# A change to a kernel

A Trainium2 kernel in raw Bass. Each change is traced through the code before it is run; then its result is given, and at the end why.

## The inputs

From the reference program:

~~~python
kernel_name = 'mk_xattn_ffn_d4_seqx_r8_7ae67a'
~~~

The reference program's inputs, by name, type and shape:

~~~text
x: float32 [8, 256, 128]
ctx_1024: float32 [8, 256, 128]
fside_BxSxS2_0: float32 [8, 256, 256]
mask_BxSxS2_bk0: bool [8, 256, 256]
mask_Bx1xSxS2_ik1: int32 [8, 1, 256, 256]
mask_Bx1xSxS2_if1: int32 [8, 1, 256, 256]
L0_xattn_position_bias: float32 [16, 256, 256]
L0_xattn_Wq: float32 [1024, 128]
L0_xattn_Wk: float32 [1024, 128]
L0_xattn_Wv: float32 [1024, 128]
L0_xattn_Wo: float32 [128, 1024]
L0_ffn_keys: float32 [16, 128]
L0_ffn_w1: float32 [16, 512, 128]
L0_ffn_b1: float32 [16, 512]
L0_ffn_w2: float32 [16, 128, 512]
L0_ffn_b2: float32 [16, 128]
L0_ffn_rw: float32 [16, 128]
L0_ffn_rb: float32 [16]
L1_xattn_Wq: float32 [128, 128]
L1_xattn_bq: float32 [128]
L1_xattn_Wk: float32 [128, 128]
L1_xattn_bk: float32 [128]
L1_xattn_Wv: float32 [128, 128]
L1_xattn_bv: float32 [128]
L1_xattn_Wo: float32 [128, 128]
L1_xattn_bo: float32 [128]
L1_ffn_gate_w: float32 [8, 128]
L1_ffn_lb_bias: float32 [8]
L1_ffn_expert_gate_w: float32 [8, 64, 128]
L1_ffn_expert_up_w: float32 [8, 64, 128]
L1_ffn_expert_down_w: float32 [8, 128, 64]
L1_ffn_shared_gate_w: float32 [128, 128]
L1_ffn_shared_up_w: float32 [128, 128]
L1_ffn_shared_down_w: float32 [128, 128]
L2_ffn_gate_w: float32 [16, 128]
L2_ffn_w1: float32 [16, 64, 128]
L2_ffn_w2: float32 [16, 128, 64]
L2_ffn_sfc1: float32 [256, 128]
L2_ffn_sfc2: float32 [256, 128]
L2_ffn_sfc3: float32 [128, 256]
L3_xattn_Wq: float32 [128, 128]
L3_xattn_bq: float32 [128]
L3_xattn_Wk: float32 [128, 128]
L3_xattn_bk: float32 [128]
L3_xattn_Wv: float32 [128, 128]
L3_xattn_bv: float32 [128]
L3_xattn_Wo: float32 [128, 128]
L3_xattn_bo: float32 [128]
L3_ffn_fast_b: float32 [16, 16]
L3_ffn_w_fc: float32 [512, 128]
L3_ffn_w_proj: float32 [128, 512]
L3_ffn_u: float32 [512, 16]
L3_ffn_v: float32 [16, 128]
L3_ffn_gate: float32 []
~~~

## The kernel

This version passes the check below. Parts that the changes do not touch are left out, as marked.

~~~python
# ... lines 1 to 4 stand in the diff
F32 = mybir.dt.float32
F16 = mybir.dt.float16
BF16 = mybir.dt.bfloat16
I32 = mybir.dt.int32
U32 = mybir.dt.uint32
U8 = mybir.dt.uint8
ALU = mybir.AluOpType
ACT = mybir.ActivationFunctionType
AX = mybir.AxisListType
P = 128
B = 8
S = 256
SB = S // P
D = 128
TILES = B * SB
CHUNK = 512
CT = CHUNK // P
CHUNKS = B * S // CHUNK
H = 16
HG = 4
GROUPS = H // HG
DH0 = 64
DH = D // H
PAIRS = H // 2
# ... lines 29 to 31 left out
EMAX = 16
# ... lines 33 to 35 left out
LIFT = 10 * float(np.log(2.0))
EPS = 1e-5
ROUND = 1.5 * 2.0 ** 23
def shape_constants():
    pos = np.arange(S, dtype=np.float64)
    base = (np.arange(0, DH, 2) + 0.4 * DH) / (1.4 * DH)
    scale = base[None, :] ** (pos / 512.0)[:, None]
    freq = 1.0 / 10000.0 ** (np.arange(DH // 2) / (DH // 2))
    angle = pos[:, None] * freq[None, :]
    gamma = 1.0 - np.exp(np.linspace(np.log(1 / 32), np.log(1 / 512), H))
    sign = np.tile([-1.0, 1.0], DH // 2)
    turn = []
    for s, g in ((scale, gamma[None, :] ** pos[:, None]), (1 / scale, gamma[None, :] ** -pos[:, None])):
        for f in (np.cos(angle), np.sin(angle)):
            row = np.repeat(f * s, 2, axis=-1)
            if f[0, 0] == 0.0:
                row = row * sign
            turn.append((g[:, :, None] * row[:, None, :]).reshape(S, D))
    turn = np.stack(turn).reshape(4, SB, P, D).transpose(2, 0, 1, 3)
# ... lines 55 to 62 stand in the diff
    drop = np.broadcast_to(drop[:, :, None], (P, HG, P))
    at = np.broadcast_to(np.arange(EMAX, dtype=float), (P, EMAX))
    return {
        "c_eye": np.eye(P), "c_turn": turn, "c_split": split, "c_causal": causal, "c_own": own,
        "c_block": block, "c_expert": expert.astype(float), "c_at": at,
        "c_drop": drop,
    }
class Chain:
    def __init__(self, eng, sem):
        self.eng, self.sem, self.base, self.n = eng, sem, 0, 0
    def step(self, ins):
        ins.then_inc(self.sem, 1)
        self.n += 1
        return self
    def settle(self):
        self.eng.wait_ge(self.sem, self.base + self.n)
    def turn(self, i, per):
        self.start, self.per = self.base + self.n, per
        self.base, self.n = i * per + self.start, 0
    def turned(self, turns):
        assert self.n == self.per, (self.n, self.per)
        self.base, self.n = self.start + turns * self.per, 0
def wait(eng, sem, value):
    if isinstance(value, int) and value <= 0:
        return
    eng.wait_ge(sem, value)
def wait_alone(eng, sem, value, step):
    eng.wait_ge(sem, value)
    eng.sem_inc(step, 1)
class Seq:
    def __init__(self, i, p):
        self.i, self.p, self.b = i, p, i * 2 + p
    def move(self, n):
        return Seq(self.i + (self.p + n) // 2, (self.p + n) % 2) if n else self
def build(nc, io, out, upto=99):
    ctx = ExitStack()
# ... lines 99 to 105 stand in the diff
        def take(shape, dt=F32):
            n = int(np.prod(shape))
            words = -(-n * mybir.dt.size(dt) // 32) * 8
            assert top[0] + words <= width, (top[0], words)
            flat = sbuf[:, top[0]:top[0] + words]
            top[0] += words
            flat = (flat if dt == F32 else flat.bitcast(dt))[:, 0:n]
            if len(shape) == 2:
                flat = flat.rearrange("p (a b) -> p a b", b=shape[1])
            if len(shape) == 3:
                flat = flat.rearrange("p (a b c) -> p a b c", b=shape[1], c=shape[2])
            return flat
        x = take([TILES, D])
        xn_t = take([B * S])
        eye = take([P])
        eye16 = take([P], BF16)
        ones = take([P])
        drop = take([HG, P], BF16)
        split = take([2])
        half = take([TILES])
        phases = top[0]
        drop32 = take([HG, P])
        top[0] = 36800
        far = {}
        for name, shape in (
            ("keys_t", [EMAX]), ("rw_t", [EMAX]), ("rb", [EMAX]), ("b2", [D]), ("at", [EMAX]),
            ("wq1", [HG, P]), ("wk1", [HG, P]), ("wv1", [D]), ("wo1", [D]), ("bq1", [HG]), ("bk1", [HG]),
            ("bv1", [D]), ("bo1", [D]),
            ("gate1", [E1]), ("lb1", [E1]), ("wg1", [5, P]), ("wu1", [5, P]), ("wd1", [5, D]), ("expert", [EMAX // 2, P]),
            ("gate2", [E2]), ("wg2", [10, P]), ("wu2", [2, P]), ("wd2", [10, D]),
# ... lines 136 to 142 stand in the diff
        const_in = sem("const_in")
        far_in = sem("far_in")
        w0_in = sem("w0_in")
        biast_in = [sem(f"biast_in{g}") for g in range(GROUPS)]
        biasq_in = [sem(f"biasq_in{g}") for g in range(GROUPS)]
        eyes_ready = sem("eyes_ready")
        sp_step = sem("sp_step")
        far_loads = [0]
        FAR_LOADS = len(far)
        x_done = sem("x_done")
        x_steps = [0]
        nonlocal_x = [0]
        programs = {"sync": [], "gpsimd": [], "scalar": [], "vector": [], "tensor": []}
        dve_chain = sem("dve_chain")
        chains = {}
        def dve(eng):
            if "v" not in chains:
                chains["v"] = Chain(eng, dve_chain)
            return chains["v"]
        def start_sync(sp):
            sp.dma_start(x, io["x"]).then_inc(x_in, 16)
            sp.dma_start(eye, io["c_eye"]).then_inc(const_in, 16)
            sp.dma_start(split, io["c_split"]).then_inc(const_in, 16)
            sp.dma_start(drop32, io["c_drop"]).then_inc(const_in, 16)
        def start_vector(v):
# ... lines 168 to 171 left out
            v.tensor_copy(eye16, eye).then_inc(eyes_ready, 1)
        programs["sync"].append(start_sync)
        programs["vector"].append(start_vector)
        def far_sync(sp):
            wait(sp, x_done, nonlocal_x[0])
            for name, tile in far.items():
                src = io[name]
                rows = src.shape[0]
                if name in ("rb", "lb1"):
                    src = src.partition_broadcast(P) if len(src.shape) == 1 else src.to_broadcast(list(tile.shape))
                    rows = P
                sp.dma_start(tile[0:rows], src).then_inc(far_in, 16)
# ... lines 184 to 198 left out
        xn = take([TILES, D])
# ... lines 200 to 222 left out
        def norm(kind, need_t=True):
# ... lines 224 to 226 left out
            def vector(v):
                c = dve(v)
                v.wait_ge(x_in, 16)
                wait(v, x_done, at_x)
                if n == 0:
                    v.memset(half, -0.5).then_inc(nrm_dve, 1)
# ... lines 233 to 238 left out
                v.tensor_scalar(var, mv[:, :, 1], EPS, None, ALU.add).then_inc(nrm_dve, 1)
# ... lines 240 to 245 left out
            def pool(g):
                g.wait_ge(nrm_dve, n + 2)
                g.tensor_tensor(rstd, var, half, ALU.pow).then_inc(nrm_rstd, 1)
# ... lines 249 to 258 left out
            def scalar(act):
                for k in range(CHUNKS):
                    act.wait_ge(nrm_turned, CHUNKS * nt + k + 1)
                    act.activation(xn_t[:, k * CHUNK:(k + 1) * CHUNK], bank[k % 2][:, :], ACT.Copy).then_inc(nrm_xt, 1)
# ... lines 263 to 270 left out
        def gate(layer):
            E = (E0, E1, E2)[layer]
# ... lines 273 to 287 left out
            def vector(v):
                c = dve(v)
                if layer == 0:
# ... lines 291 to 294 left out
                    v.wait_ge(g_psum, base["psum"] + 1)
# ... lines 296 to 299 left out
                got = bank[2][:, 0:TILES * E].rearrange("p (t e) -> p t e", e=E)
                v.wait_ge(g_psum, base["psum"] + (1 if layer else 2))
# ... lines 302 to 304 left out
                elif layer == 1:
                    c.step(v.tensor_tensor(L, got, far["lb1"].unsqueeze(1).to_broadcast([P, TILES, E]), ALU.add))
                    c.settle()
                    v.tensor_scalar(hit[:, :, 0:E], L, -1.0, None, ALU.mult).then_inc(g_val, 1)
# ... lines 309 to 334 left out
                G, C, Hh, Hw = gates[:, :, 0:E], chosen[:, :, 0:E], hit[:, :, 0:E], hitw[:, :, 0:E]
                slots = far["at"][:, 0:E].unsqueeze(1).to_broadcast([P, TILES, E])
                for k in range(K):
                    first = k == 0
# ... lines 339 to 345 left out
                if layer == 1:
                    v.tensor_reduce(sums[:, 0:E], G.rearrange("p t e -> p e t"), AX.X, ALU.add)
                    v.tensor_reduce(sums[:, E:2 * E], C.rearrange("p t e -> p e t"), AX.X, ALU.add).then_inc(g_ready, 2)
                    v.wait_ge(g_psum, base["psum"] + 2)
# ... lines 350 to 358 left out
                if layer == 0:
                    for k in range(CHUNKS):
                        v.wait_ge(g_psum, base["psum"] + 3 + k)
                        xs = x[:, CT * k:CT * k + CT, :]
                        v.tensor_tensor(xs, xs, bank[k][:, :].rearrange("p (t d) -> p t d", d=D), ALU.add)\
                         .then_inc(x_done, 1)
            def scalar(act):
# ... lines 366 to 370 left out
                for k in range(CHUNKS):
                    act.wait_ge(g_turned, base["turned"] + k + 1)
                    act.activation(gates_t[0:E, k * CHUNK:(k + 1) * CHUNK], bank[4 + k][0:E, :], ACT.Copy)\
                       .then_inc(g_t, 1)
            def tensor(pe):
# ... lines 376 to 386 left out
                pe.wait_ge(g_ready, base["ready"] + (2 if layer == 1 else 1))
# ... lines 388 to 396 left out
                if layer == 0:
                    for k in range(CHUNKS):
                        pe.wait_ge(g_t, base["turned"] + k + 1)
# ... lines 400 to 408 left out
        SCORES_AHEAD = 7
        MIX_BEHIND = 3
        PROJECT_AT = {12: list(range(12)), 5: [1, 3, 5, 7, 11]}
        OUT_AT = {12: [3, 4, 6, 7, 8], 5: [3, 4]}
        MASKS_AT = [1, 13]
        def plan(first, last, jobs):
            project_at, out_at = PROJECT_AT[jobs], OUT_AT[jobs]
            for n in range(H):
                g, j = divmod(n, HG)
                ahead = divmod(n + SCORES_AHEAD, H)
# ... lines 419 to 462 left out
        def walk(eng, steps, jobs, chain=None):
# ... lines 464 to 478 left out
        def attention(layer, need_t):
            wide = layer == 0
            masked = layer < 3
# ... lines 482 to 504 left out
            x0 = x_steps[0]
# ... lines 506 to 530 left out
            else:
# ... lines 532 to 534 left out
                spread = take([2, S], F16)
# ... lines 536 to 550 left out
            VS = hd + 2
            val = [take([SB, 2, H * VS], F16) for _ in range(2)]
            OT = PAIRS // 2 if wide else 1
            S_BANK, W_BANK, O_BANK, PR, TR = (0, 1), (2, 3), (4, 5), 6, 7
            JOBS = 12 if wide else 5
            QK_JOBS = 8 if wide else 4
# ... lines 557 to 638 left out
            def pool(g):
                if wide:
                    for k in range(GROUPS):
                        g.dma_start(bias_q[:, HG * k:HG * k + HG, :], io["bias0_q"][:, HG * k:HG * k + HG, :])\
                         .then_inc(biasq_in[k], 16)
                else:
                    g.wait_ge(x_done, x0)
                for p in range(2):
                    if not wide:
                        g.memset(qs[p], 0.0)
                    g.memset(val[p], 0.0).then_inc(s["vready"], 1)
                g.wait_ge(s["vready"], 2)
                for p in range(2):
                    g.memset(val[p][:, :, 0, :].rearrange("p t (h c) -> p t h c", c=VS)[:, :, :, hd:hd + 1], 1.0)\
                     .then_inc(s["vready"], 1)
                def split_(g_, q, k, _):
                    g_.wait_ge(s["evacuated"], q.b * JOBS + k + 1)
                    to, _ = part_tiles(q, k)
                    g_.tensor_tensor(to[1], like(x32[:, k % 2, :], to[1]), to[0], ALU.subtract).then_inc(s["halved"], 1)
                def weigh(g_, q, g, j):
                    g_.wait_ge(s["exps"], head(q, g, j) * 2 + 2)
                    g_.tensor_tensor(p_low[:, j, :], exps[:, j, :], p_high[:, j, :], ALU.subtract)\
                      .then_inc(s["probs"], 1)
                steps = {"weigh": weigh}
                if wide:
                    steps["split"] = split_
                walk(g, steps, JOBS)
            def tensor(pe):
# ... lines 667 to 697 left out
                def scores(pe, q, g, j):
                    n = head(q, g, j)
                    wait(pe, s["maxed"], n - 1)
                    if g == 0 and j == 0:
                        if wide:
                            pe.wait_ge(s["evacuated"], q.b * JOBS + QK_JOBS)
                        else:
                            pe.wait_ge(s["halved"], q.b * JOBS + QK_JOBS + AHEAD)
                        if masked:
                            pe.wait_ge(s["masks"], q.b * 2 + 1)
                    sc = bank[S_BANK[j % 2]]
                    if wide:
                        if isinstance(q.b, int) and q.b == 0 and j == 0:
                            pe.wait_ge(biasq_in[g], 16)
                        r, t = 64 * (j % 2), 2 * g + j // 2
                        pe.matmul(sc[:, :], eye16, bias_q[:, HG * g + j, :], start=True, stop=False, skip_group_check=True)
                        pe.matmul(sc[:, :], eye16, add_q[q.p], start=False, stop=False, skip_group_check=True)
                        for m in range(SB):
                            last = pe.matmul(sc[:, m * S:(m + 1) * S], qh[q.p][r:r + DH0, t, m * P:(m + 1) * P],
                                             kh[q.p][r:r + DH0, t, :], start=False, stop=m == 1, skip_group_check=True)
                    else:
                        if masked:
                            pe.matmul(sc[:, :], eye16, add_q[q.p], start=True, stop=False, skip_group_check=True)
                        for m in range(SB):
                            last = pe.matmul(sc[:, m * S:(m + 1) * S], qs[q.p][:, g, j, m * P:(m + 1) * P],
                                             ks[q.p][:, g, :], start=not masked, stop=True,
                                             skip_group_check=masked)
                    last.then_inc(s["scored"], 1)
# ... lines 726 to 761 left out
                def mix(pe, q, g, j):
                    n = head(q, g, j)
                    pe.wait_ge(s["probs"], n + 1)
                    h = HG * g + j
                    if h == 0:
                        pe.wait_ge(s["halved"], q.b * JOBS + JOBS + AHEAD)
                    if wide:
                        if j % 2 == 0:
                            wait(pe, s["gathered"], q.b * PAIRS + h // 2 - 1)
                        o, first, base = bank[O_BANK[(h // 2) % 2]], j % 2 == 0, (j % 2) * SB
                    else:
                        if h == 0:
                            wait(pe, s["gathered"], q.b)
                        o, first, base = bank[O_BANK[q.p]], h == 0, 0
                    vh, vl = (val[q.p][:, :, k, h * VS:(h + 1) * VS] for k in range(2))
                    for m in range(SB):
                        at = (base + m) * VS if wide else (m * H + h) * VS
                        for t in range(SB):
                            keys = slice(t * S + m * P, t * S + (m + 1) * P)
                            for k, (a, b_) in enumerate(((p_high, vh), (p_high, vl), (p_low, vh))):
                                last = pe.matmul(o[:, at:at + VS], a[:, j, keys], b_[:, t, :],
                                                 start=first and m == 0 and t == 0 and k == 0, stop=t == 1 and k == 2,
                                                 skip_group_check=True)
                    last.then_inc(s["mixed"], 1)
# ... lines 786 to 810 left out
            def scalar(act):
# ... lines 812 to 814 left out
                def project(act, q, k, _):
# ... lines 816 to 819 left out
                    if wide or k >= QK_JOBS:
# ... lines 821 to 825 left out
                        scale = DH0 ** -0.5 if wide and k < QK_JOBS // 2 else 1.0
                        to, src = part_tiles(q, k)
# ... lines 828 to 844 left out
                def weigh(act, q, g, j):
# ... lines 846 to 848 left out
                    src = biased[:, j % 2, :] if masked else bank[W_BANK[j % 2]][:, :]
# ... lines 850 to 859 left out
            def vector(v):
# ... lines 861 to 869 left out
                def masks(v, q, k, _):
# ... lines 871 to 878 left out
                    else:
                        v.wait_ge(mask_in[q.p], q.i * 64 + 64)
                        wait(v, s["masks"], q.b * 2 + k)
                        if k == 0:
                            wait(v, s["scored"], q.b * H - H)
# ... lines 884 to 886 left out
                def split_(v, q, k, _):
# ... lines 888 to 893 left out
                    if k == 0:
                        wait(v, s["vready"], 2)
                    kind, pair = divmod(k, 2)
                    c.step(v.tensor_copy(high[:, n, :], x32[:, n, :])).settle()
                    if k == 0:
                        wait(v, s["weighed"], q.b * H - H)
# ... lines 900 to 902 left out
                    if kind == 0:
                        c.step(last).settle()
                        for j in range(HG):
                            rows = slice(j * P // HG, (j + 1) * P // HG)
                            last = v.tensor_copy(qs[q.p][rows, 2 * pair:2 * pair + 2, j, :], spread[rows])
                    last.then_inc(s["halved"], 1)
                def scores(v, q, g, j):
                    v.wait_ge(s["scored"], head(q, g, j) + 1)
                    v.tensor_reduce(row_max[:, g % 2, :, j], bank[S_BANK[j % 2]][:, :].rearrange("p (m c) -> p m c", c=S),
                                    AX.X, ALU.max).then_inc(s["maxed"], 1)
                def cut(v, q, g, _):
                    v.wait_ge(s["maxed"], group(q, g) * HG + HG)
                    if not (isinstance(q.b, int) and q.b == g == 0):
                        v.wait_ge(s["turned"], 1 + (tr_job("maxima", q, g - 1) if g else tr_job("maxima", q.move(-1), GROUPS - 1)))
# ... lines 917 to 921 left out
                def weigh(v, q, g, j):
# ... lines 923 to 926 left out
                    wait(v, s["exps"], n * 2 - 2)
                    if not wide and g == 0 and j == 0:
                        v.wait_ge(s["masks"], q.b * 2 + 2)
                    if wide:
                        if isinstance(q.b, int) and q.b == 0 and j == 0:
                            v.wait_ge(biast_in[g], 16)
                        add = bias_t[:, HG * g + j, :]
                    else:
                        add = add_t[q.p]
                    v.tensor_tensor(biased[:, j % 2, :], bank[W_BANK[j % 2]][:, :], add, ALU.add).then_inc(s["biased"], 1)
                def mix(v, q, g, j):
                    if not wide or j % 2 == 0:
                        return
                    pair = 2 * g + j // 2
                    v.wait_ge(s["mixed"], head(q, g, j) + 1)
                    o = bank[O_BANK[pair % 2]]
                    o = o[:, 0:2 * SB * VS].rearrange("p (j m c) -> p j m c", j=2, c=VS)
                    rd = rden[:, pair % 2]
                    wait(v, s["gathered"], q.b * PAIRS + pair - 1)
                    c.step(v.tensor_scalar(rd, o[:, :, :, hd], 1 / BIG, None, ALU.max)).settle()
                    c.step(v.reciprocal(rd, rd)).settle()
                    to = att[q.p].rearrange("p m (h d) -> p h m d", d=hd)[:, 2 * pair:2 * pair + 2]
                    v.tensor_tensor(to, o[:, :, :, 0:hd], rd.unsqueeze(3).to_broadcast([P, 2, SB, hd]), ALU.mult)\
                     .then_inc(s["gathered"], 1)
                def gather(v, q, _, __):
                    if wide:
                        return
                    v.wait_ge(s["mixed"], q.b * H + H)
                    o = bank[O_BANK[q.p]][:, 0:SB * H * VS].rearrange("p (m h c) -> p m h c", h=H, c=VS)
                    c.step(v.reciprocal(rden, o[:, :, :, hd])).settle()
                    v.tensor_tensor(att[q.p].rearrange("p m (h d) -> p m h d", d=hd), o[:, :, :, 0:hd],
                                    rden.unsqueeze(3).to_broadcast([P, SB, H, hd]), ALU.mult).then_inc(s["gathered"], 1)
                def out(v, q, _, __):
                    v.wait_ge(s["turned"], tr_job("out", q) + 1)
                    xs = x[:, bass.ds(q.b * SB, SB), :]
                    v.tensor_tensor(xs, bank[TR][:, 0:S].rearrange("p (t d) -> p t d", d=D), xs, ALU.add)\
                     .then_inc(x_done, 1)
                    v.wait_ge(x_done, q.b + 1 + x0)
                    v.sem_inc(s["freed"], 1)
                steps = {"masks": masks, "scores": scores, "cut": cut, "weigh": weigh,
# ... lines 967 to 976 left out
        def experts0(gated):
# ... lines 978 to 987 left out
            x0 = x_steps[0]
# ... lines 989 to 994 left out
            SCALE = 2.0 ** 8
# ... lines 996 to 1008 left out
            def sync(sp):
                def load(i, p):
                    e = i * 2 + p
                    sp.dma_start(w1[p], io["w1"][bass.ds(e, 1)].rearrange("e p f -> p (e f)")).then_inc(w_in[p], 16)
                    sp.dma_start(w2[p], io["w2"][bass.ds(e, 1)].rearrange("e p t d -> p (e t d)")).then_inc(w_in[p], 16)
                    sp.dma_start(b1[p], io["b1"][bass.ds(e, 1)].rearrange("e p f -> p (e f)")).then_inc(w_in[p], 16)
                wait(sp, x_done, nonlocal_x[0])
                load(0, 0)
                load(0, 1)
                with sp.Fori(1, E0 // 2) as i:
                    for p in range(2):
                        wait_alone(sp, s["down"], i * TU - TU + (p + 1) * U, sp_step)
                        load(i, p)
            def pool(g):
                g.sem_inc(s["low"], LOW_AHEAD)
                g.wait_ge(nrm_xt, normed)
                for k in range(CHUNKS):
                    c = slice(k * CHUNK, (k + 1) * CHUNK)
                    g.tensor_copy(x16[:, 0, c], xn_t[:, c]).then_inc(s["x16"], 1)
                    g.wait_ge(s["x16"], 2 * k + 1)
                    g.tensor_tensor(x16[:, 1, c], xn_t[:, c], x16[:, 0, c], ALU.subtract).then_inc(s["x16"], 1)
                with g.Fori(0, E0 // 2) as i:
                    for u in range(TU):
                        g.wait_ge(s["hidden"], i * TU + u + 1)
                        g.tensor_tensor(hid16[1][:, u % BUFS, :], hid[:, u % 4, :], hid16[0][:, u % BUFS, :], ALU.subtract)\
                         .then_inc(s["low"], 1)
            def tensor(pe):
                pe.wait_ge(x_done, x0)
# ... lines 1037 to 1050 left out
                def down(i, u):
# ... lines 1052 to 1056 left out
                    for j in range(CT):
                        for k, (h, w) in enumerate(PASSES):
                            last = pe.matmul(bank[4 + out_no % 2][:, j * P:(j + 1) * P],
# ... lines 1060 to 1062 left out
                                             skip_group_check=True)
# ... lines 1064 to 1074 left out
            def scalar(act):
                with act.Fori(0, E0 // 2) as i:
                    for u in range(TU):
# ... lines 1078 to 1081 left out
                        for to in (hid[:, u % 4, :], hid16[0][:, u % BUFS, :]):
                            last = act.activation(to, bank[u % 4][:, :], ACT.Gelu, bias=b1[u // U][:, u % FT0:u % FT0 + 1],
                                                  scale=1 / SCALE)
                        last.then_inc(s["hidden"], 1)
            def vector(v):
# ... lines 1087 to 1094 left out
                def turn(i, last_turn):
                    for n in range(2 * CHUNKS):
                        p, k = divmod(n, CHUNKS)
                        v.wait_ge(s["down"], i * TU + (n + 1) * FT0)
                        v.wait_ge(x_done, i * 2 * CHUNKS + n + x0)
                        for j in range(CT):
                            t = CT * k + j
                            last = v.scalar_tensor_tensor(x[:, t, :], bank[4 + n % 2][:, j * P:(j + 1) * P],
                                                          small_gates[:, t, bass.ds(i * 2 + p, 1)], x[:, t, :],
                                                          ALU.mult, ALU.add)
                        last.then_inc(x_done, 1)
                        v.wait_ge(x_done, i * 2 * CHUNKS + n + 1 + x0)
                        v.sem_inc(s["added"], 1)
                        if k == 0 and not (last_turn and p):
                            split_weights(i + p, 1 - p)
# ... lines 1110 to 1112 left out
                v.wait_ge(x_done, x0)
# ... lines 1114 to 1123 left out
        def feed_forward(layer, waits):
# ... lines 1125 to 1132 left out
            x0 = x_steps[0]
# ... lines 1134 to 1136 left out
            E = (0, E1, E2, 0)[layer]
# ... lines 1138 to 1142 left out
            if layer == 3:
# ... lines 1144 to 1148 left out
                scale = take([8])
# ... lines 1150 to 1154 left out
            else:
                wg, wu, wd = (far[f"w{c}{layer}"] for c in "gud")
                spread = expert1 if layer == 1 else far["expert"]
                SCALE = 2.0 ** 8
# ... lines 1159 to 1164 left out
            def pool(g):
                g.wait_ge(nrm_xt, normed)
                for k in range(CHUNKS):
                    c = slice(k * CHUNK, (k + 1) * CHUNK)
                    g.tensor_copy(x16[:, 0, c], xn_t[:, c]).then_inc(s["x16"], 1)
                    g.wait_ge(s["x16"], 2 * k + 1)
                    g.tensor_tensor(x16[:, 1, c], xn_t[:, c], x16[:, 0, c], ALU.subtract).then_inc(s["x16"], 1)
# ... lines 1172 to 1190 left out
            def tensor(pe):
                pe.sem_inc(s["down"], K)
                pe.wait_ge(x_done, x0)
# ... lines 1194 to 1198 left out
                if layer == 3:
# ... lines 1200 to 1202 left out
                    pe.matmul(bank[1][:, :], far["v"][0:16, :], low[0:16, :], start=True, stop=True).then_inc(made_pe, 1)
# ... lines 1204 to 1209 left out
                with pe.Fori(0, CHUNKS // 2) as i:
# ... lines 1211 to 1230 left out
                    def down(u):
                        p, t = divmod(u, NT)
                        pe.wait_ge(s["hidden"], i * 2 * NT + u + 1 + K)
                        if t == 0:
                            pe.wait_ge(x_done, i * 2 + x0)
                        for j in range(CT):
                            last = pe.matmul(bank[6 + p][:, j * P:(j + 1) * P], hid[:, u % K, j * P:(j + 1) * P],
                                             wd[:, t, :], start=t == 0 and j == 0, stop=t == NT - 1,
                                             skip_group_check=True)
# ... lines 1240 to 1245 left out
            def scalar(act):
                with act.Fori(0, CHUNKS // 2) as i:
                    for u in range(2 * NT):
                        act.wait_ge(s["inner"], i * 2 * NT + u + 1)
                        act.wait_ge(s["hidden"], i * 2 * NT + u + 1)
                        act.activation(acted[:, u % K, :], bank[u % 2][:, :], ACT.Relu if layer == 3 else ACT.Silu,
                                       scale=1.0 if layer == 3 else 1 / SCALE)\
                           .then_inc(s["acted"], 1)
            def vector(v):
                c = dve(v)
                v.sem_inc(s["hidden"], K)
                if layer == 3:
                    v.wait_ge(made_pe, 1)
                    v.tensor_copy(low[0:16, :], bank[0][0:16, :]).then_inc(made, 1)
                    for n, (w, to, shape) in enumerate(((far["w_fc"], fc_e, 4), (far["w_proj"], proj_e, 1))):
# ... lines 1261 to 1275 left out
                        v.tensor_tensor(to3, t3, sc.unsqueeze(2).to_broadcast(wide), ALU.mult).then_inc(made, 1)
# ... lines 1277 to 1285 left out
                with v.Fori(0, CHUNKS // 2) as i:
                    c.turn(i, 2 * (routed if layer == 1 else 0))
                    for u in range(2 * NT):
# ... lines 1289 to 1294 left out
                        elif up_of(t) and gated(t):
                            c.step(v.scalar_tensor_tensor(h, bank[2 + u % 2][:, :], 1 / SCALE, a, ALU.mult, ALU.mult)).settle()
                            last = v.tensor_tensor(h, h, bank[4 + u % 2][:, :], ALU.mult)
                        elif gated(t):
                            last = v.tensor_tensor(h, a, bank[4 + u % 2][:, :], ALU.mult)
                        else:
                            last = v.scalar_tensor_tensor(h, bank[2 + u % 2][:, :], 1 / SCALE, a, ALU.mult, ALU.mult)
                        last.then_inc(s["hidden"], 1)
                        if t == 0 and p == 1:
                            add(v, i, 0)
                    add(v, i, 1)
                    c.turned(CHUNKS // 2)
            def add(v, i, p):
                v.wait_ge(s["down"], i * 2 * NT + (p + 1) * NT + K)
                xs = x[:, bass.ds((i * 2 + p) * CT, CT), :]
                v.tensor_tensor(xs, bank[6 + p][:, :].rearrange("p (t d) -> p t d", d=D), xs, ALU.add).then_inc(x_done, 1)
            def sync(sp):
                with sp.Fori(0, CHUNKS) as i:
                    wait_alone(sp, x_done, i + 1 + x0, sp_step)
                    sp.dma_start(out[:, bass.ds(i * CT, CT), :], x[:, bass.ds(i * CT, CT), :]).then_inc(stored, 16)
                sp.wait_ge(stored, 16 * CHUNKS)
            programs["tensor"].append(tensor)
            programs["scalar"].append(scalar)
            programs["vector"].append(vector)
            if layer < 3:
                programs["gpsimd"].append(pool)
            if layer == 3:
                programs["sync"].append(sync)
        def retention():
            s = {k: sem("r_" + k) for k in (
                "rotated",
                "turned",
                "spread",
                "scored",
                "masked",
                "mixed",
# ... lines 1331 to 1488 stand in the diff
        def sublayers():
            norm(0)
            attention(0, turns[0])
            yield
            nonlocal_x[0] = x_steps[0]
            programs["sync"].append(far_sync)
            norm(1)
            experts0(gate(0))
            yield
            norm(2)
            attention(1, turns[0])
            yield
            norm(3)
            feed_forward(1, [(g_t, gate(1)), (g_const, 2)])
            yield
            norm(4, need_t=False)
            retention()
            yield
            norm(5)
            feed_forward(2, [(g_t, gate(2))])
            yield
            norm(6)
            attention(3, turns[0])
            yield
            norm(7)
            feed_forward(3, [(nrm_xt, CHUNKS * turns[0])])
            yield
        for n, _ in enumerate(sublayers()):
            if n + 1 == upto:
                break
        block = ctx.enter_context(nc.Block())
        @block.sync
# ... lines 1521 to 1539 left out
def laid_out(a):
# ... lines 1541 to 1565 left out
    rows = (HG * np.arange(GROUPS)[:, None, None] + np.arange(HG)[None, :, None]) * DH + np.arange(32)[None, None] % DH
    rows = rows.reshape(GROUPS, P)
# ... lines 1568 to 1597 left out
def kernel(**inputs):
# ... lines 1599 to 1602 left out
    io = {n: nc.dram_tensor(n, a.shape, mybir.dt.from_np(a.dtype), kind="ExternalInput").ap()
# ... lines 1604 to 1608 left out
~~~

## The check

Each version is built for the chip and then run in the instruction-level simulator with its race detector on. The run must end, and the outputs must be finite and agree with the reference within bounds. A version can fail by a data race, a semaphore race, a deadlock, NaN or inf, wrong values, a read of memory that it has not written, or a refusal by the build. The simulator fills memory that was never written with NaN and refuses most reads of bytes that still belong to an earlier tile.

## Change 1, to the kernel above

~~~diff
--- before.py
+++ after.py
@@ -1,4 +1,5 @@
 from contextlib import ExitStack
+from itertools import product
 import numpy as np
 import concourse.bass as bass
 from concourse import mybir
@@ -55,8 +56,8 @@
     p = np.arange(P)
     row = p % 32
     split = np.stack([-(row // 8 >= 2).astype(float), -(row // 8 % 2 == 1).astype(float)], 1)
-    causal = (p[None, :] >= p[:, None]).astype(float)
-    own = (p[:, None] // DH == np.arange(H)[None, :]).astype(float)
+    causal = (np.arange(P // 2)[None, :] >= p[:, None] % (P // 2)).astype(float)
+    own = (p[:, None] // DH % HG == np.arange(HG)[None, :]).astype(float)
     block = (p[:, None] // DH == p[None, :] // DH).astype(float)
     expert = (np.arange(EMAX)[:, None, None] == 2 * np.arange(EMAX // 2)[None, :, None] + p[None, None, :] // 64)
     drop = -(p[:, None] // 2 == np.arange(HG)[None, :] * (P // HG // 2)).astype(float)
@@ -99,7 +100,8 @@
     with ctx:
         def sem(name):
             return ctx.enter_context(nc.semaphore(name))
-        bank = [ctx.enter_context(nc.psum_tensor(f"bank{k}", [P, 512], F32)) for k in range(8)]
+        psum = ctx.enter_context(nc.psum_tensor("bank", [P, 8 * 512], F32))
+        bank = [psum[:, k * 512:(k + 1) * 512] for k in range(8)]
         width = 53100
         sbuf = ctx.enter_context(nc.sbuf_tensor("sbuf", [P, width], F32))
         top = [0]
@@ -136,7 +138,7 @@
             ("wq3", [HG, P]), ("wk3", [HG, P]), ("wv3", [D]), ("wo3", [D]), ("bq3", [HG]), ("bk3", [HG]),
             ("bv3", [D]), ("bo3", [D]),
             ("w_fc", [4, D]), ("w_proj", [F0]), ("u_t", [F0]), ("v", [D]), ("fast_b", [16]), ("gate", [1]),
-            ("causal", [P]), ("own", [H]), ("block", [P]), ("turn", [4 * SB * D]),
+            ("causal", [P // 2]), ("own", [HG]), ("block", [P]), ("turn", [4 * SB * D]),
         ):
             far[name] = take(shape)
         x_in = sem("x_in")
@@ -1331,158 +1333,150 @@
                 "state",
                 "kept",
                 "output",
-                "ready",
             )}
-            c_in = [sem(f"r_c_in{p}") for p in range(2)]
+            LOADS = 4
+            c_in = [sem(f"r_c_in{k}") for k in range(LOADS)]
             x0 = x_steps[0]
-            x_steps[0] += B
+            x_steps[0] += 2 * B
             normed = CHUNKS * norms[0]
             top[0] = body
-            tok = [take([SB, D]) for _ in range(2)]
+            C = P // 2
+            tok = take([TILES, D])
             qk = [take([2, SB, D]) for _ in range(2)]
             turn_a = take([2, SB, D])
             turn_b = take([2, SB, D])
             k_t = [take([S]) for _ in range(2)]
             q_t = [take([S]) for _ in range(2)]
-            q_own = [take([H, S]) for _ in range(2)]
-            v_own = [take([SB, H * D + 8 * H]) for _ in range(2)]
-            prob = take([3, HG, P])
-            kept = take([P])
+            q_own = [take([HG, S]) for _ in range(2)]
+            prob = [take([H // 2, SB, C]) for _ in range(4)]
+            scored = psum[:, 0:GROUPS * 512].rearrange("p (g j t c) -> p g j t c", j=HG, t=SB, c=C)
+            kept = [take([3, P]) for _ in range(2)]
             assert top[0] <= 36800
             turn = far["turn"].rearrange("p (k t d) -> p k t d", k=4, d=D)
-            UNITS = SB * GROUPS
-            def plan_r(first, last):
-                for u in range(UNITS):
-                    yield "scores", 0, u
-                    if u >= 1:
-                        yield "mix", 0, u - 1
-                    if u == 1 and not last:
-                        yield "rotate", 1, 0
-                    if u == 2:
-                        yield "state", 0, 0
-                    if u == 4 and not last:
-                        yield "turn", 1, 0
-                    if u == 1 and not first:
-                        yield "add", -1, 0
-                yield "mix", 0, UNITS - 1
-                yield "inter", 0, 0
-            def walk_r(eng, steps, chain=None):
-                def go(order, at):
-                    for name, ahead, u in order:
-                        if name in steps:
-                            steps[name](eng, at.move(ahead), u)
-                go([("rotate", 0, 0), ("turn", 0, 0)], Seq(0, 0))
-                go(plan_r(True, False), Seq(0, 0))
-                with eng.Fori(0, B // 2 - 1) as i:
-                    if chain:
-                        chain.turn(i, steps["chained"])
-                    go(plan_r(False, False), Seq(i, 1))
-                    go(plan_r(False, False), Seq(i + 1, 0))
-                    if chain:
-                        chain.turned(B // 2 - 1)
-                go(plan_r(False, True), Seq(B // 2 - 1, 1))
-                go([("add", 0, 0)], Seq(B // 2 - 1, 1))
+            def out_at(half):
+                return bank[6 + half][C * half:C * half + C, 0:S]
             def sync(sp):
                 wait(sp, x_done, x0)
-                def load(i, p):
-                    sp.dma_start(tok[p], io["ctx"][:, bass.ds((i * 2 + p) * SB, SB), :]).then_inc(c_in[p], 16)
-                load(0, 0)
-                load(0, 1)
-                with sp.Fori(1, B // 2) as i:
-                    for p in range(2):
-                        wait_alone(sp, s["state"], i * 2 + p - 1, sp_step)
-                        wait_alone(sp, s["spread"], i * 2 + p - 1, sp_step)
-                        load(i, p)
-            def pool(g):
-                g.wait_ge(x_done, x0)
-                for p in range(2):
-                    g.memset(v_own[p], 0.0).then_inc(s["ready"], 1)
+                per = TILES // LOADS
+                for k in range(LOADS):
+                    sp.dma_start(tok[:, k * per:k * per + per], io["ctx"][:, k * per:k * per + per, :])\
+                      .then_inc(c_in[k], 16)
             def tensor(pe):
-                def turn_pe(pe, q, _):
-                    pe.wait_ge(s["rotated"], q.b + 1)
-                    wait(pe, s["spread"], q.b)
+                def turn_pe(b):
+                    pe.wait_ge(s["rotated"], b + 1)
+                    wait(pe, s["spread"], b)
                     for k in range(2):
                         for t in range(SB):
-                            last = pe.transpose(bank[2][:, k * S + t * P:k * S + (t + 1) * P], qk[q.p][:, k, t, :], eye)
+                            last = pe.transpose(bank[4][:, k * S + t * P:k * S + (t + 1) * P], qk[b % 2][:, k, t, :], eye)
                     last.then_inc(s["turned"], 1)
-                def scores(pe, q, u):
-                    t, g = divmod(u, GROUPS)
-                    if u == 0:
-                        pe.wait_ge(s["spread"], q.b + 1)
-                    wait(pe, s["masked"], q.b * UNITS + u - 1)
-                    pe.matmul(bank[u % 2][:, :], k_t[q.p][:, t * P:(t + 1) * P],
-                              q_own[q.p][:, HG * g:HG * g + HG, t * P:(t + 1) * P], start=True, stop=True)\
-                      .then_inc(s["scored"], 1)
-                def mix(pe, q, u):
-                    t, g = divmod(u, GROUPS)
-                    pe.wait_ge(s["masked"], q.b * UNITS + u + 1)
-                    if u == 0:
-                        wait(pe, x_done, q.b - 1 + x0)
-                    for j in range(HG):
-                        h = HG * g + j
-                        last = pe.matmul(bank[4 + q.p][:, t * P:(t + 1) * P], prob[:, u % 3, j, :],
-                                         v_own[q.p][:, t, h * D:(h + 1) * D], start=u == 0 and j == 0,
-                                         stop=g == GROUPS - 1 and j == HG - 1 and t == 0, skip_group_check=True)
+                def scores(b, k):
+                    pe.wait_ge(s["spread"], b + 1)
+                    wait(pe, s["masked"], 2 * (b - 1) + k + 1)
+                    for t, half in product(range(SB), range(2)):
+                        for g in range(2 * k, 2 * k + 2):
+                            at = t * P + half * C
+                            last = pe.matmul(scored[C * half:C * half + C, g, :, t, :],
+                                             k_t[b % 2][32 * g:32 * g + 32, at:at + C],
+                                             q_own[b % 2][32 * g:32 * g + 32, :, at:at + C], start=True, stop=True)
+                    last.then_inc(s["scored"], 1)
+                def state(b):
+                    wait(pe, s["kept"], b)
+                    key = qk[b % 2]
+                    pe.matmul(bank[5][:, 0:P], key[0:C, 1, 0, :], tok[0:C, SB * b, :], start=True, stop=True,
+                              skip_group_check=True)
+                    pe.matmul(bank[5][:, P:2 * P], key[:, 1, 0, :], tok[:, SB * b, :], start=False, stop=True,
+                              skip_group_check=True)
+                    pe.matmul(bank[5][:, 2 * P:3 * P], key[:, 1, 0, :], tok[:, SB * b, :], start=False, stop=False,
+                              skip_group_check=True)
+                    pe.matmul(bank[5][:, 2 * P:3 * P], key[0:C, 1, 1, :], tok[0:C, SB * b + 1, :], start=False, stop=True,
+                              skip_group_check=True).then_inc(s["state"], 1)
+                def mix(b, k):
+                    pe.wait_ge(s["masked"], 2 * b + k + 1)
+                    if k == 0:
+                        wait(pe, x_done, x0 + 2 * b if b else 0)
+                    p = prob[(2 * b + k) % 4]
+                    for h in range(H // 2 * k, H // 2 * (k + 1)):
+                        for t in range(SB):
+                            for half in range(2):
+                                rows = slice(C * half, C * half + C)
+                                last = pe.matmul(out_at(half)[:, t * D + h * DH:t * D + (h + 1) * DH],
+                                                 p[rows, h % (H // 2), t, :],
+                                                 tok[rows, SB * b + t, h * DH:(h + 1) * DH], start=t == 0 and h == 0,
+                                                 stop=t == 0 and half == 0 and h % (H // 2) == H // 2 - 1,
+                                                 skip_group_check=True)
                     last.then_inc(s["mixed"], 1)
-                def state(pe, q, _):
-                    pe.wait_ge(s["rotated"], q.b + 1)
-                    wait(pe, s["kept"], q.b)
-                    pe.matmul(bank[3][:, 0:P], qk[q.p][:, 1, 0, :], tok[q.p][:, 0, :], start=True, stop=True)\
-                      .then_inc(s["state"], 1)
-                def inter(pe, q, _):
-                    pe.wait_ge(s["kept"], q.b + 1)
-                    pe.matmul(bank[4 + q.p][:, P:2 * P], q_t[q.p][:, P:2 * P], kept, start=False, stop=True,
-                              skip_group_check=True).then_inc(s["output"], 1)
-                walk_r(pe, {"turn": turn_pe, "scores": scores, "mix": mix, "state": state, "inter": inter})
+                def inter(b):
+                    pe.wait_ge(s["kept"], b + 1)
+                    for k in range(3):
+                        t, half = divmod(k + 1, 2)
+                        last = pe.matmul(out_at(half)[:, t * D:(t + 1) * D],
+                                         q_t[b % 2][:, (k + 1) * C:(k + 2) * C], kept[b % 2][:, k, :], start=False,
+                                         stop=True, skip_group_check=True)
+                    last.then_inc(s["output"], 1)
+                turn_pe(0)
+                for b in range(B):
+                    for k in range(2):
+                        scores(b, k)
+                    state(b)
+                    if b + 1 < B:
+                        turn_pe(b + 1)
+                    for k in range(2):
+                        mix(b, k)
+                    inter(b)
             def scalar(act):
                 act.wait_ge(far_in, 16 * FAR_LOADS)
-                act.wait_ge(s["ready"], 2)
-                def turn_act(act, q, _):
-                    act.wait_ge(s["turned"], q.b + 1)
-                    wait(act, s["output"], q.b - 1)
-                    act.activation(k_t[q.p], bank[2][:, S:2 * S], ACT.Copy)
-                    act.activation(q_t[q.p], bank[2][:, 0:S], ACT.Copy)
-                    for t in range(SB):
-                        act.activation(v_own[q.p][:, t, 0:H * (D + DH)].rearrange("p (h c) -> p h c", c=D + DH)[:, :, 0:DH],
-                                       tok[q.p][:, t, :].rearrange("p (h d) -> p h d", d=DH), ACT.Copy)
-                    for h in range(H):
-                        last = act.activation(q_own[q.p][:, h, :], bank[2][:, 0:S], ACT.Copy, scale=far["own"][:, h:h + 1])
-                    last.then_inc(s["spread"], 1)
-                walk_r(act, {"turn": turn_act})
+                for b in range(B):
+                    act.wait_ge(s["turned"], b + 1)
+                    wait(act, s["output"], b - 1)
+                    act.activation(k_t[b % 2], bank[4][:, S:2 * S], ACT.Copy)
+                    for j in range(HG):
+                        act.activation(q_own[b % 2][:, j, :], bank[4][:, 0:S], ACT.Copy, scale=far["own"][:, j:j + 1])
+                    act.activation(q_t[b % 2], bank[4][:, 0:S], ACT.Copy).then_inc(s["spread"], 1)
             def vector(v):
                 c = dve(v)
                 v.wait_ge(far_in, 16 * FAR_LOADS)
                 v.wait_ge(nrm_xn, normed)
-                def rotate(v, q, _):
-                    v.wait_ge(c_in[q.p], q.i * 16 + 16)
-                    wait(v, s["state"], q.b - 1)
+                def rotate(b):
+                    v.wait_ge(c_in[b * SB * LOADS // TILES], 16)
+                    wait(v, s["state"], b - 1)
                     for k in range(2):
-                        src = tok[q.p] if k else xn[:, bass.ds(q.b * SB, SB), :]
+                        src = (tok if k else xn)[:, b * SB:(b + 1) * SB, :]
                         pair = src.rearrange("p t (n two) -> p t n two", two=2)
                         ta, tb = turn_a[:, k], turn_b[:, k].rearrange("p t (n two) -> p t n two", two=2)
                         sn = turn[:, 2 * k + 1].rearrange("p t (n two) -> p t n two", two=2)
                         v.tensor_tensor(ta, src, turn[:, 2 * k], ALU.mult)
                         v.tensor_tensor(tb[:, :, :, 0], pair[:, :, :, 1], sn[:, :, :, 0], ALU.mult)
                         c.step(v.tensor_tensor(tb[:, :, :, 1], pair[:, :, :, 0], sn[:, :, :, 1], ALU.mult)).settle()
-                        last = v.tensor_tensor(qk[q.p][:, k], ta, turn_b[:, k], ALU.add)
+                        last = v.tensor_tensor(qk[b % 2][:, k], ta, turn_b[:, k], ALU.add)
                     last.then_inc(s["rotated"], 1)
-                def scores(v, q, u):
-                    v.wait_ge(s["scored"], q.b * UNITS + u + 1)
-                    wait(v, s["mixed"], q.b * UNITS + u - 2)
-                    v.tensor_tensor(prob[:, u % 3], bank[u % 2][:, :].rearrange("p (h c) -> p h c", c=P),
-                                    far["causal"].unsqueeze(1).to_broadcast([P, HG, P]), ALU.mult).then_inc(s["masked"], 1)
-                def state(v, q, _):
-                    v.wait_ge(s["state"], q.b + 1)
-                    wait(v, s["output"], q.b)
-                    v.tensor_tensor(kept, bank[3][:, 0:P], far["block"], ALU.mult).then_inc(s["kept"], 1)
-                def add(v, q, _):
-                    v.wait_ge(s["output"], q.b + 1)
-                    xs = x[:, bass.ds(q.b * SB, SB), :]
-                    v.tensor_tensor(xs, bank[4 + q.p][:, 0:S].rearrange("p (t d) -> p t d", d=D), xs, ALU.add)\
-                     .then_inc(x_done, 1)
-                walk_r(v, {"rotate": rotate, "scores": scores, "state": state, "add": add, "chained": 4}, c)
+                def mask(b, k):
+                    v.wait_ge(s["scored"], 2 * b + k + 1)
+                    wait(v, s["mixed"], 2 * (b - 2) + k + 1)
+                    n = H // 2 * SB
+                    v.tensor_tensor(prob[(2 * b + k) % 4].rearrange("p h t c -> p (h t) c"),
+                                    psum[:, 1024 * k:1024 * k + 1024].rearrange("p (n c) -> p n c", c=C),
+                                    far["causal"].unsqueeze(1).to_broadcast([P, n, C]), ALU.mult)                     .then_inc(s["masked"], 1)
+                def state(b):
+                    v.wait_ge(s["state"], b + 1)
+                    wait(v, s["output"], b - 1)
+                    v.tensor_tensor(kept[b % 2], bank[5][:, 0:3 * P].rearrange("p (k d) -> p k d", d=P),
+                                    far["block"].unsqueeze(1).to_broadcast([P, 3, P]), ALU.mult).then_inc(s["kept"], 1)
+                def add(b):
+                    v.wait_ge(s["output"], b + 1)
+                    for half in range(2):
+                        xs = x[C * half:C * half + C, b * SB:(b + 1) * SB, :]
+                        v.tensor_tensor(xs, out_at(half).rearrange("p (t d) -> p t d", d=D), xs, ALU.add)\
+                         .then_inc(x_done, 1)
+                rotate(0)
+                rotate(1)
+                for b in range(B):
+                    for k in range(2):
+                        mask(b, k)
+                    state(b)
+                    if b + 2 < B:
+                        rotate(b + 2)
+                    add(b)
             programs["sync"].append(sync)
-            programs["gpsimd"].append(pool)
             programs["tensor"].append(tensor)
             programs["scalar"].append(scalar)
             programs["vector"].append(vector)
~~~

### Trace

1. Hunks in order.
- Import of `product`.
- `causal` becomes [128, 64] and `own` becomes [128, 4]. The `far` tiles change to `[P // 2]` and `[HG]`.
- Eight PSUM tensors become one [P, 4096] `psum`, with `bank` as slices.
- Semaphore `ready` goes and `c_in` becomes four. `x_steps` grows by `2 * B`.
- Retention is rewritten without loops. Buffers: `tok` over all tiles, `q_own` of 4, four `prob` slots, two `kept` of 3 blocks. `v_own` and the pool program go.
- Banks: 0-3 scores, 4 transposes, 5 state, 6 and 7 outputs by half.

2. Constants. `io[name]` is [128, 64] against `far["causal"]` [128, 64], and [128, 4] against `own`. The number of far entries is unchanged, so `16 * FAR_LOADS` stands. ACT reads `far["own"][:, j:j+1]` for j 0..3 and DVE broadcasts `causal` [P, 16, 64]; both engines wait on `far_in` first.

3. PSUM allocation. 4096 fp32 is 16 KiB per partition, exactly PSUM. `bank[k]` is 512 columns, one 2 KiB bank. Visible users index it with forms such as `[:, :]`, `[0:E, ...]` or `[0:16, :]`, which a slice takes as well as a tensor does.

4. SBUF. Old words: 512+1024+1024+512+512+8192+8704+1536+128 = 22144. New: 2048+1024+1024+512+512+2048+4096+768 = 12032. The total shrinks below the same 36800 limit.

5. Score shapes. `scored` is (g 4, j 4, t 2, c 64) = 2048 columns, and bank g holds group g. The output `scored[64*half:.., g, :, t, :]` is [64, 4, 64], 256 columns inside one bank. Stationary `k_t[32g:32g+32, at:at+64]` gives K=32, M=64; moving `q_own` is [32, 4, 64]. Row starts 0/32/64/96 and output starts 0/64 are positions the Trainium skill allows in its TensorE page. Do different row tiles meet in one bank, which its PSUM page calls a collision? Row tile g writes only bank g, so no. Each write has `start=True` on its own columns and nothing accumulates, so cleared bits lose nothing.

6. Score mathematics. `own` keeps p//8 % 4 == j; inside rows 32g..32g+31 that is head 4g+j. Output partition is the key in a half, column is the query; `causal` keeps c >= p%64. The mask reads `psum[:, 1024*k : +1024]` as [P, 16, 64], order (g, j, t), equal to (h%8, t) of `prob`. A DVE read across two banks is allowed on trn2. One PSUM input, one SBUF input and an SBUF output are legal.

7. Mix. For h, t, half: lhsT `prob[rows, h%8, t, :]` is [64, 64], rhs is `tok[rows, 2b+t, 8h:8h+8]`, output [64, 8] at partitions 64*half of bank 6+half. Row tile 0 writes bank 6 and row tile 64 writes bank 7, so these do not collide. `start` holds at t=0, h=0 for each half: bank 6 quadrants 0-1 and bank 7 quadrants 2-3 are cleared once. Later columns find clear bits and overwrite. For k=1, h starts at 8 and no start recurs.

8. Inter. k=0 goes to (t0, half1), k=1 to (t1, half0), k=2 to (t1, half1), with query columns 64, 128, 192. The `state` blocks are keys 0..63, 0..127, and 0..127 plus 128..191, matching those queries. In bank 5 the first matmul starts and clears all columns, the second and third overwrite clear bits, and the fourth adds to the third. Inter adds onto set bits from mix. All values are right.

9. Stop flags. Mix gives `stop` only at t=0, half 0, h%8==7, so heads 0..6 at t=0, half 0 never see one. Does that spoil the read? `last_mm` has no effect on the data, and `skip_group_check=True` is on each of these calls. How the builder treats the flags beyond that is not printed; some risk remains.

10. PE against DVE, scores. b=0: waits are for -1 and 0, skipped; banks 0-3 are idle since layer 1's experts, because `rotated` follows `nrm_xn`, which follows `x_done`. b=1, k=0: `masked >= 1`, k=1: `masked >= 2`; b=7: 13 and 14. Each is exactly the previous read of those banks. `prob` slot: mask(2,0) waits `mixed >= 1` before reusing slot 0; mask(7,1) waits 12, mix(5,1), slot 3. Correct.

11. ACT and bank 4. turn_pe(b+1) waits `spread >= b+1`, incremented by the last ACT read, `q_t`. ACT at b waits `output >= b-1`, i.e. inter(b-2), so `q_t`, `k_t` and `q_own` of that parity are free. At b=7 that is 6, inter(5).

12. `qk`, bank 5 and `kept`. rotate(b+2) waits `state >= b+1`; the transposes of b precede state(b) on PE. PE state(b) waits `kept >= b`, DVE's read of bank 5 at b-1. DVE state(b) waits `output >= b-1` before overwriting `kept[b%2]`, last read by inter(b-2). Its read of `qk` needs `rotated >= b+1`, no longer waited in `state` itself; turn_pe(b), earlier on PE, waits it.

13. `tok`. Who orders PE's reads after the DMA? rotate(b) waits `c_in[b//2] >= 16`; b=0,1 use load 0 with tiles 0..3, b=7 load 3 with tiles 12..15. PE has passed `rotated >= b+1`. Sync writes after `x_done >= x0`, past every layer-1 use of the region.

14. DVE back-to-back. rotate(1) overwrites `turn_a[:, 0]` read in rotate(0). Between them stands the k=1 `settle`, an increment of a later DVE instruction, and the queue is FIFO. The `qk` add reads `ta` and `tb` after `settle`. These hazards are covered.

15. `x_done`. add(b) makes two increments, total 16 = `2 * B`. mix(b,0) waits `x0 + 2*b`: 2 at b=1, 14 at b=7, both halves of the previous add. Bank 6 is not overwritten before its read. Later sublayers take `x_steps[0]`. b=0 waits nothing, but `masked >= 1` already follows the norm. Removing the pool program removes both increments of `ready`, and its only waiter, `act.wait_ge(s["ready"], 2)`, goes from the scalar program.

16. Progress. PE: scores(b), state(b), turn(b+1), mix(b), inter(b). DVE: mask(b), state(b), rotate(b+2), add(b). turn(b+1) needs rotate(b+1), done at DVE turn b-1, or before the loop for b=0. add(b) needs inter(b), which of DVE turn b needs only mask(b) and state(b). ACT b+1 needs inter(b-1). b=7: no turn, no rotate; add(7) last. No cycle. The chain keeps a plain integer `base + n`, which the next `turn` adds to.

17. Weighing: no race, lost value or cycle was found. The riskiest new access is PE's overwrite of banks 6 and 7 in mix, closed by `wait(pe, x_done, x0 + 2 * b if b else 0)`. Residual doubt lies in the K=32, M=64 tile at row 96 and the stop flags. The forecast is a pass.

Verdict before the run: it passes the check (chance of passing: 80 in 100).

### Result

The version passed the check. It also gave the right result on a Trainium2 chip.

## Why change 1 passed

A near version failed with a data race:

~~~text
PsumBankConflict: PSUM bank conflict (core 0): DVE READ(bank) and the earlier PE WRITE(bank) both use PSUM bank 0, partitions 0-31, and nothing orders them: the earlier instruction is PE instruction #10296 and engine DVE is only synchronized with PE instructions through #10295.
Prior Instruction I-15034 :  PE Matmult wait:S[r_spread]>=1 out=[dt.float32@bank_set+256:[[4096, 64], [1, 256]]] in=[dt.float32@sbuf_set+16608:[[53100, 32], [256, 4], [1, 64]], dt.float32@sbuf_set+15584:[[53100, 32], [1, 64]]] start_tensor_calc=True stop_tensor_calc=True tile_size=(32, 64) tile_position=(0, 0) 
[cut]
~~~

From that version to this one (the hunks that bear on the fault; 2 others are left out):

~~~diff
--- before.py
+++ after.py
@@ -1348,10 +1349,11 @@
             q_t = [take([S]) for _ in range(2)]
             q_own = [take([HG, S]) for _ in range(2)]
-            prob = [take([H, C]) for _ in range(4)]
+            prob = [take([H // 2, SB, C]) for _ in range(4)]
+            scored = psum[:, 0:GROUPS * 512].rearrange("p (g j t c) -> p g j t c", j=HG, t=SB, c=C)
             kept = [take([3, P]) for _ in range(2)]
             assert top[0] <= 36800
             turn = far["turn"].rearrange("p (k t d) -> p k t d", k=4, d=D)
-            def out_at(b, half):
-                return bank[6 + half][C * half:C * half + C, (b % 2) * S:(b % 2) * S + S]
+            def out_at(half):
+                return bank[6 + half][C * half:C * half + C, 0:S]
             def sync(sp):
                 wait(sp, x_done, x0)
@@ -1368,11 +1370,11 @@
                             last = pe.transpose(bank[4][:, k * S + t * P:k * S + (t + 1) * P], qk[b % 2][:, k, t, :], eye)
                     last.then_inc(s["turned"], 1)
-                def scores(b, t):
+                def scores(b, k):
                     pe.wait_ge(s["spread"], b + 1)
-                    wait(pe, s["masked"], 2 * (b - 1) + t + 1)
-                    for half in range(2):
-                        for g in range(GROUPS):
+                    wait(pe, s["masked"], 2 * (b - 1) + k + 1)
+                    for t, half in product(range(SB), range(2)):
+                        for g in range(2 * k, 2 * k + 2):
                             at = t * P + half * C
-                            last = pe.matmul(bank[g][C * half:C * half + C, t * S:t * S + S],
+                            last = pe.matmul(scored[C * half:C * half + C, g, :, t, :],
                                              k_t[b % 2][32 * g:32 * g + 32, at:at + C],
                                              q_own[b % 2][32 * g:32 * g + 32, :, at:at + C], start=True, stop=True)
@@ -1389,15 +1391,18 @@
                     pe.matmul(bank[5][:, 2 * P:3 * P], key[0:C, 1, 1, :], tok[0:C, SB * b + 1, :], start=False, stop=True,
                               skip_group_check=True).then_inc(s["state"], 1)
-                def mix(b, t):
-                    pe.wait_ge(s["masked"], 2 * b + t + 1)
-                    if t == 0:
-                        wait(pe, x_done, x0 + 2 * (b - 1) if b > 1 else 0)
-                    p = prob[(2 * b + t) % 4]
-                    for h in range(H):
-                        for half in range(2):
-                            rows = slice(C * half, C * half + C)
-                            last = pe.matmul(out_at(b, half)[:, t * D + h * DH:t * D + (h + 1) * DH], p[rows, h, :],
-                                             tok[rows, SB * b + t, h * DH:(h + 1) * DH], start=t == 0 and h == 0,
-                                             stop=t == 0 and half == 0 and h == H - 1, skip_group_check=True)
+                def mix(b, k):
+                    pe.wait_ge(s["masked"], 2 * b + k + 1)
+                    if k == 0:
+                        wait(pe, x_done, x0 + 2 * b if b else 0)
+                    p = prob[(2 * b + k) % 4]
+                    for h in range(H // 2 * k, H // 2 * (k + 1)):
+                        for t in range(SB):
+                            for half in range(2):
+                                rows = slice(C * half, C * half + C)
+                                last = pe.matmul(out_at(half)[:, t * D + h * DH:t * D + (h + 1) * DH],
+                                                 p[rows, h % (H // 2), t, :],
+                                                 tok[rows, SB * b + t, h * DH:(h + 1) * DH], start=t == 0 and h == 0,
+                                                 stop=t == 0 and half == 0 and h % (H // 2) == H // 2 - 1,
+                                                 skip_group_check=True)
                     last.then_inc(s["mixed"], 1)
                 def inter(b):
@@ -1411,11 +1416,11 @@
                 turn_pe(0)
                 for b in range(B):
-                    for t in range(SB):
-                        scores(b, t)
+                    for k in range(2):
+                        scores(b, k)
                     state(b)
                     if b + 1 < B:
                         turn_pe(b + 1)
-                    for t in range(SB):
-                        mix(b, t)
+                    for k in range(2):
+                        mix(b, k)
                     inter(b)
             def scalar(act):
@@ -1445,12 +1450,11 @@
                         last = v.tensor_tensor(qk[b % 2][:, k], ta, turn_b[:, k], ALU.add)
                     last.then_inc(s["rotated"], 1)
-                def mask(b, t):
-                    v.wait_ge(s["scored"], 2 * b + t + 1)
-                    wait(v, s["mixed"], 2 * (b - 2) + t + 1)
-                    got = psum[:, 0:GROUPS * 512].rearrange("p (g c) -> p g c", c=512)[:, :, t * S:t * S + S]
-                    v.tensor_tensor(prob[(2 * b + t) % 4].rearrange("p (g j) c -> p g j c", j=HG),
-                                    got.rearrange("p g (j c) -> p g j c", c=C),
-                                    far["causal"].unsqueeze(1).unsqueeze(1).to_broadcast([P, GROUPS, HG, C]),
-                                    ALU.mult).then_inc(s["masked"], 1)
+                def mask(b, k):
+                    v.wait_ge(s["scored"], 2 * b + k + 1)
+                    wait(v, s["mixed"], 2 * (b - 2) + k + 1)
+                    n = H // 2 * SB
+                    v.tensor_tensor(prob[(2 * b + k) % 4].rearrange("p h t c -> p (h t) c"),
+                                    psum[:, 1024 * k:1024 * k + 1024].rearrange("p (n c) -> p n c", c=C),
+                                    far["causal"].unsqueeze(1).to_broadcast([P, n, C]), ALU.mult)                     .then_inc(s["masked"], 1)
                 def state(b):
                     v.wait_ge(s["state"], b + 1)
@@ -1462,17 +1466,15 @@
                     for half in range(2):
                         xs = x[C * half:C * half + C, b * SB:(b + 1) * SB, :]
-                        v.tensor_tensor(xs, out_at(b, half).rearrange("p (t d) -> p t d", d=D), xs, ALU.add)\
+                        v.tensor_tensor(xs, out_at(half).rearrange("p (t d) -> p t d", d=D), xs, ALU.add)\
                          .then_inc(x_done, 1)
                 rotate(0)
                 rotate(1)
                 for b in range(B):
-                    for t in range(SB):
-                        mask(b, t)
+                    for k in range(2):
+                        mask(b, k)
                     state(b)
                     if b + 2 < B:
                         rotate(b + 2)
-                    if b:
-                        add(b - 1)
-                add(B - 1)
+                    add(b)
             programs["sync"].append(sync)
             programs["tensor"].append(tensor)
~~~

The riskiest place is PE filling score banks while DVE reads others. `scores(b, k)` writes only groups `range(2 * k, 2 * k + 2)`, so banks 2k and 2k+1. `mask(b, k)` reads `psum[:, 1024 * k:1024 * k + 1024]`, the same two banks. While `mask(0, 0)` reads banks 0 and 1, `scores(0, 1)` writes banks 2 and 3. Reuse one sequence later is held by `wait(pe, s["masked"], 2 * (b - 1) + k + 1)`.

The near version split by `t`. Its `scores(b, t)` wrote columns `t * S:t * S + S` of all four banks, and `mask(b, t)` read that half of all four. The message's Matmult waits `r_spread` >= 1 and writes bank+256 at tile position (0, 0): `scores(0, 1)`, group 0, first half. The unordered DVE read is very likely `mask(0, 0)`: other columns, same bank 0, partitions 0-31. The rule, in the message and the skill's PSUM page, is one engine per bank and quadrant whatever the columns.

Banks 6 and 7 had the same weakness. `add(b - 1)` could read one half of the columns while `mix(b)` wrote the other, since the wait covered only `add(b - 2)`. Now `x0 + 2 * b` waits for both increments of `add(b - 1)`. No run shows that second conflict separately.

The trace in hindsight. Steps 5, 6 and 10 decide it: group g fills bank g, the mask reads 1024 columns, and the waits (1 and 2 at b=1, 13 and 14 at b=7) name the last read of those banks. They leave unsaid that `scores(b, 1)` runs beside `mask(b, 0)` on disjoint banks, the point the near version failed on. Step 15 closes the output banks: 2 at b=1, 14 at b=7. The sums 22144 and 12032 in step 4 recount correctly. Step 2 rests on left-out input code for the new constants' shapes. The doubts in steps 9 and 17, about stop flags and the K=32, M=64 tile at row 96, are settled by the simulator pass and, separately, the chip's right result.

To carry over. When a change splits PSUM work so that one engine fills a part while another reads the rest, check that the parts are disjoint in bank or quadrant, since disjoint columns of one bank still collide.
